# A change to a kernel

A Trainium2 kernel in Tile. Each change is traced through the code before it is run; then its result is given, and at the end why.

## The inputs

From the reference program:

~~~python
kernel_name = 'mk_adaln_d2_jaxref_r8_5f5e69'
~~~

The reference program's inputs, by name, type and shape:

~~~text
L0_attn_X: float32 [32, 256, 128]
L0_attn_W_q: float32 [128, 128]
L0_attn_W_k: float32 [128, 128]
L0_attn_W_v: float32 [128, 128]
L0_attn_b_q: float32 [128]
L0_attn_b_k: float32 [128]
L0_attn_b_v: float32 [128]
L0_ffn_w_gate: float32 [352, 128]
L0_ffn_w_up: float32 [352, 128]
L0_ffn_w_down: float32 [128, 352]
L0_c: float32 [32, 128]
L0_wmod: float32 [128, 768]
L1_attn_qkv_kernel: float32 [128, 384]
L1_attn_qkv_bias: float32 [1, 384]
L1_ffn_gate_w: float32 [8, 128]
L1_ffn_w1: float32 [8, 128, 704]
L1_ffn_w2: float32 [8, 704, 128]
L1_ffn_w3: float32 [8, 128, 704]
L1_c: float32 [32, 128]
L1_wmod: float32 [128, 768]
~~~

## The kernel

This version passes the check below. Parts that the changes do not touch are left out, as marked.

~~~python
import math
from collections import deque
from contextlib import ExitStack
import concourse.bass as bass
import concourse.tile as tile
from concourse import mybir
from concourse.masks import make_identity
from concourse._compat import with_exitstack
F32 = mybir.dt.float32
BF16 = mybir.dt.bfloat16
I32 = mybir.dt.int32
U32 = mybir.dt.uint32
AF = mybir.ActivationFunctionType
ALU = mybir.AluOpType
AX = mybir.AxisListType
PSUM = bass.MemoryType.PSUM
P = 128
D = 128
TPG = 4
GT = TPG * P
# ... lines 21 to 26 left out
class Steps:
    def __init__(self):
        self.todo = deque()
        self.n = 0
    def add(self, gen):
        self.todo.append(gen)
    def step(self):
        while self.todo:
            try:
                next(self.todo[0])
                return True
            except StopIteration:
                self.todo.popleft()
        return False
    def drain(self):
        while self.step():
            pass
@with_exitstack
def adaln_two_layers(ctx: ExitStack, tc: tile.TileContext, ins, out: bass.AP):
    nc = tc.nc
    X = ins["L0_attn_X"].flatten_outer_dims()
    NTOK = X.shape[0]
    NG = NTOK // GT
    NB = ins["L0_c"].shape[0]
    HID0 = ins["L0_ffn_w_gate"].shape[0]
    HCH = [(c, min(P, HID0 - c)) for c in range(0, HID0, P)]
# ... lines 53 to 55 left out
    HID1 = ins["L1_ffn_w1"].shape[2]
    NCH = 2 * HID1 // P
    PAIRS = [(a, b) for a in range(ACTIVE) for b in range(a + 1, ACTIVE)]
    NP = len(PAIRS)
    ST = 256
    NTILE = (NTOK + NP * (ST - 1)) // ST
    ROWS = NP * NTOK
    TOKEN, WEIGHT, RES, GATE, ROW = D, D + 1, D + 3, 2 * D + 3, 3 * D + 3
    NONE = 1 << 20
    HEADS, G, C = 16, 16, 8
    HPT = P // HEADS
    NPOS = HEADS * G
    SCALE0 = 1.0 / math.sqrt(D)
    SCALE1 = 1.0 / math.sqrt(2.0 * D)
    const = ctx.enter_context(tc.tile_pool(name="const", bufs=1))
    xpool = ctx.enter_context(tc.tile_pool(name="xres", bufs=1))
    ln = ctx.enter_context(tc.tile_pool(name="ln", bufs=3))
    dram = ctx.enter_context(tc.tile_pool(name="dram", bufs=1, space=bass.MemoryType.DRAM))
    def const_load(name, src, shape):
# ... lines 75 to 80 stand in the diff
    def mod_load(name, src, shape):
        t = mp.tile(shape, F32, tag=name, name=name)
        nc.sync.dma_start(t, src)
        return t
    c_sb = [mod_load(f"c{l}", ins[f"L{l}_c"], [NB, D]) for l in range(2)]
    wmod_sb = [mod_load(f"wmod{l}", ins[f"L{l}_wmod"], [D, 6 * D]) for l in range(2)]
    xg = []
    for g in range(NG):
        xg.append(xpool.tile([P, TPG, D], F32, tag=f"x{g}", name=f"x{g}"))
    def load_x(g):
        nc.sync.dma_start(xg[g], X[g * GT : (g + 1) * GT, :].rearrange("(i p) d -> p i d", p=P))
    load_x(0)
    wq = const_load("wq", ins["L0_attn_W_q"], [D, D])
    wk = const_load("wk", ins["L0_attn_W_k"], [D, D])
    wv = const_load("wv", ins["L0_attn_W_v"], [D, D])
    bq = const_load("bq", ins["L0_attn_b_q"].unsqueeze(1), [D, 1])
    bk = const_load("bk", ins["L0_attn_b_k"].unsqueeze(1), [D, 1])
    bv = const_load("bv", ins["L0_attn_b_v"].partition_broadcast(P), [P, D])
    for g in range(1, NG):
# ... lines 100 to 110 stand in the diff
    empty = mp.tile([P, ROW], F32, tag="empty", name="empty")
    nc.gpsimd.memset(empty, 0.0)
    nc.gpsimd.memset(empty[:, TOKEN : TOKEN + 1].bitcast(I32), NONE)
    for n in range(NP):
        nc.sync.dma_start(
            slots[n * NTOK : n * NTOK + ST, :].rearrange("(p n) c -> p n c", p=P),
            empty.unsqueeze(1).to_broadcast([P, ST // P, ROW]),
        )
    ident = const.tile([P, P], F32, tag="ident", name="ident")
    make_identity(nc, ident)
    mhalf = const.tile([P, TPG], F32, tag="mhalf", name="mhalf")
    nc.gpsimd.memset(mhalf, -0.5)
    modT = []
    for l in range(2):
        sc = mp.tile([NB, D], F32, tag=f"sc{l}", name=f"sc{l}")
        nc.scalar.activation(sc, c_sb[l], AF.Silu)
        pt = mps.tile([P, 512], F32, tag="mps", name=f"mps_t{l}")
        nc.tensor.transpose(pt[:, :NB], sc, ident[:NB, :NB])
        scT = mp.tile([D, NB], F32, tag=f"scT{l}", name=f"scT{l}")
        nc.vector.tensor_copy(scT, pt[:, :NB])
        pm = mps.tile([P, 512], F32, tag="mps", name=f"mps_m{l}")
        for k in range(6):
            nc.tensor.matmul(
                pm[:, k * NB : (k + 1) * NB],
# ... lines 135 to 139 left out
        m = const.tile([D, 6, NB], F32, tag=f"mod{l}", name=f"mod{l}")
        nc.vector.tensor_copy(m.rearrange("p k b -> p (k b)"), pm[:, : 6 * NB])
        for k in (1, 4):
            nc.vector.tensor_scalar_add(m[:, k, :], m[:, k, :], 1.0)
        for k in (2, 5):
            mag = mp.tile([D, NB], F32, tag=f"mag{l}{k}", name=f"mag{l}{k}")
            nc.scalar.activation(mag, m[:, k, :], AF.Abs)
            nc.vector.tensor_scalar_max(mag, mag, 0.25)
            sgn = mp.tile([D, NB], F32, tag=f"sgn{l}{k}", name=f"sgn{l}{k}")
            nc.vector.tensor_scalar(sgn, m[:, k, :], 0.0, 2.0, ALU.is_ge, ALU.mult)
            nc.vector.scalar_tensor_tensor(m[:, k, :], sgn, -1.0, mag, ALU.add, ALU.mult)
# ... lines 151 to 156 stand in the diff
        for i in range(TPG):
            nc.vector.bn_stats(st[:, i, :], x[:, i, :])
            nc.vector.bn_aggr(mv[:, i, :], st[:, i, :])
# ... lines 160 to 169 stand in the diff
        for i in range(TPG):
            nc.tensor.transpose(ps[:, i * P : (i + 1) * P], src(i), ident)
    def modulated(dst, ps, mod, k, g):
        for h in range(2):
            b = 2 * g + h
            nc.scalar.activation(
                dst[:, h * 256 : (h + 1) * 256],
                ps[:, h * 256 : (h + 1) * 256],
                AF.Identity,
                bias=mod[:, k, b : b + 1],
                scale=mod[:, k + 1, b : b + 1],
            )
    def gated(dst, src, mod, k, g):
        for h in range(2):
            b = 2 * g + h
            nc.scalar.activation(
                dst[:, h * 256 : (h + 1) * 256],
                src[:, h * 256 : (h + 1) * 256],
                AF.Copy,
                scale=mod[:, k, b : b + 1],
            )
    def spread(ps, col):
        nc.tensor.transpose(ps, col.to_broadcast([D, P]), ident)
    def run(preps, mains):
        for _ in preps(0):
            pass
        for g in range(len(xg)):
# ... lines 197 to 201 left out
            ahead.drain()
    with ExitStack() as ph:
        sb2 = ph.enter_context(tc.tile_pool(name="a_sb2", bufs=2))
        sb4 = ph.enter_context(tc.tile_pool(name="a_sb4", bufs=4))
        ps = ph.enter_context(tc.tile_pool(name="a_ps", bufs=4, space=PSUM))
        ps_s = ph.enter_context(tc.tile_pool(name="a_ps_s", bufs=2, space=PSUM))
        ps_t = ph.enter_context(tc.tile_pool(name="a_ps_t", bufs=2, space=PSUM))
        made = {}
        def a_prep(g):
            xn = layernorm(g, "a")
            yield
            pt = ps.tile([P, 512], F32, tag="ps", name=f"a_xt{g}")
            transposed(pt, lambda i: xn[:, i, :])
            hT = sb2.tile([D, GT], F32, tag="hT", name=f"a_hT{g}")
            modulated(hT, pt, modT[0], 0, g)
            yield
            pq = ps.tile([P, 512], F32, tag="ps", name=f"a_pq{g}")
            nc.tensor.matmul(pq, lhsT=wq, rhs=hT, start=True, stop=True)
            qT = sb2.tile([D, GT], F32, tag="qT", name=f"a_qT{g}")
            nc.vector.tensor_scalar_add(qT, pq, bq)
            pk = ps.tile([P, 512], F32, tag="ps", name=f"a_pk{g}")
            nc.tensor.matmul(pk, lhsT=wk, rhs=hT, start=True, stop=True)
            kT = sb2.tile([D, GT], F32, tag="kT", name=f"a_kT{g}")
            nc.scalar.activation(kT, pk, AF.Identity, bias=bk)
            yield
            pv = ps.tile([P, TPG, D], F32, tag="ps", name=f"a_pv{g}")
# ... lines 228 to 232 left out
        def a_main(g):
            qT, kT, v = made.pop(g)
            probs = []
# ... lines 236 to 261 left out
            av = ps.tile([P, 512], F32, tag="ps", name=f"a_av{g}")
            for h in range(2):
                pt = ps_t.tile([P, 2, 256], F32, tag="pt", name=f"a_pt{g}_{h}")
# ... lines 265 to 283 left out
            po = ps.tile([P, 512], F32, tag="ps", name=f"a_po{g}")
# ... lines 285 to 288 left out
    with ExitStack() as ph:
        wsb = ph.enter_context(tc.tile_pool(name="b_w", bufs=1))
        sb2 = ph.enter_context(tc.tile_pool(name="b_sb2", bufs=2))
        sb3 = ph.enter_context(tc.tile_pool(name="b_sb3", bufs=3))
        ps = ph.enter_context(tc.tile_pool(name="b_ps", bufs=4, space=PSUM))
        ps_g = ph.enter_context(tc.tile_pool(name="b_ps_g", bufs=2, space=PSUM))
        ps_u = ph.enter_context(tc.tile_pool(name="b_ps_u", bufs=2, space=PSUM))
        def fp4(pool, dst, src, n, p, tag, name):
            F = FP4_BLOCK
# ... lines 298 to 313 left out
        for which in ("gate", "up"):
            t = wsb.tile([D, HID0], F32, tag=f"w{which}T", name=f"w{which}T")
            pw = ps.tile([P, 512], F32, tag="ps", name=f"b_pw{which}")
# ... lines 317 to 328 left out
            pw = ps.tile([P, 512], F32, tag="ps", name=f"b_pwd{ci}")
            nc.tensor.transpose(pw[:cn, :D], wq4[:, c0 : c0 + cn], ident)
            nc.scalar.copy(wdT[:cn, ci, :], pw[:cn, :D])
        made, quantised = {}, {}
        def b_prep(g):
            xn = layernorm(g, "b")
            yield
            bc = ps.tile([P, 2, 2, D], F32, tag="ps", name=f"b_bc{g}")
# ... lines 337 to 339 left out
            hm = sb2.tile([P, TPG, D], F32, tag="hm", name=f"b_hm{g}")
            per_batch = lambda a: a.rearrange("p (b i) d -> p b i d", b=2)
# ... lines 342 to 353 left out
            pt = ps.tile([P, 512], F32, tag="ps", name=f"b_xt{g}")
            transposed(pt, lambda i: hq[:, i, :])
            hT = sb2.tile([D, GT], F32, tag="hT", name=f"b_hT{g}")
            nc.scalar.copy(hT, pt)
            made[g] = hT
        def b_main(g):
            hT = made.pop(g)
            hh = sb2.tile([P, TPG, HID0], F32, tag="hh", name=f"b_hh{g}")
            for i in range(TPG):
                tok = slice(i * P, (i + 1) * P)
# ... lines 364 to 367 left out
                sl = sb3.tile([P, HID0], F32, tag="sl", name=f"b_sl{g}_{i}")
# ... lines 369 to 380 left out
        def b_down(g):
            hq2 = quantised.pop(g)
            hq2T = sb2.tile([P, len(HCH), GT], F32, tag="hq2T", name=f"b_hq2T{g}")
            py = ps.tile([P, 512], F32, tag="ps", name=f"b_py{g}")
            for ci, (c0, cn) in enumerate(HCH):
                pt = ps.tile([P, 512], F32, tag="ps", name=f"b_pt{g}_{ci}")
                transposed(pt[:cn, :], lambda i: hq2[:, i, c0 : c0 + cn])
                nc.scalar.copy(hq2T[:cn, ci, :], pt[:cn, :])
            for ci, (c0, cn) in enumerate(HCH):
                nc.tensor.matmul(
                    py, lhsT=wdT[:cn, ci, :], rhs=hq2T[:cn, ci, :],
                    start=(ci == 0), stop=(ci == len(HCH) - 1),
                )
            oT = sb2.tile([D, GT], F32, tag="oT", name=f"b_oT{g}")
            gated(oT, py, modT[0], 5, g)
            po = ps.tile([P, 512], F32, tag="ps", name=f"b_po{g}")
            transposed(po, lambda i: oT[:, i * P : (i + 1) * P])
            xf = xg[g].rearrange("p i d -> p (i d)")
# ... lines 399 to 404 stand in the diff
        sb2 = ph.enter_context(tc.tile_pool(name="c_sb2", bufs=2))
        sb3 = ph.enter_context(tc.tile_pool(name="c_sb3", bufs=3))
        sb4 = ph.enter_context(tc.tile_pool(name="c_sb4", bufs=4))
        ps = ph.enter_context(tc.tile_pool(name="c_ps", bufs=1, space=PSUM))
        ps_s = ph.enter_context(tc.tile_pool(name="c_ps_s", bufs=3, space=PSUM))
        ps_o = ph.enter_context(tc.tile_pool(name="c_ps_o", bufs=1, space=PSUM))
        wr = dw.tile([NEXP, D], F32, tag="wr", name="wr")
        nc.sync.dma_start(wr, ins["L1_ffn_gate_w"])
        pw = ps.tile([P, 512], F32, tag="ps", name="d_pwr")
        nc.tensor.transpose(pw[:, :NEXP], wr, ident[:NEXP, :NEXP])
# ... lines 415 to 421 stand in the diff
        for n in range(NP):
            nc.gpsimd.memset(nxt[:, n : n + 1], float(n * NTOK))
        before_f = one.tile([P, P], F32, tag="before_f", name="before_f")
        nc.gpsimd.memset(before_f, 1.0)
        nc.gpsimd.affine_select(
            out=before_f, in_=before_f, compare_op=ALU.is_gt, fill=0.0, base=0,
            pattern=[[1, P]], channel_multiplier=-1,
# ... lines 429 to 434 stand in the diff
        R = 8
        NBK = TPG * 4
        NU = TPG * 2
        assert L == 2 * 2 * R and P == G * R == 4 * L
        identb = one.tile([P, P], BF16, tag="identb", name="identb")
        nc.vector.tensor_copy(identb, ident)
        pos = one.tile([P, G, R], F32, tag="pos", name="pos")
        nc.gpsimd.iota(
            pos, pattern=[[1, G], [G, R]], base=0, channel_multiplier=0, allow_small_or_imprecise_dtypes=True
        )
        posf = pos.rearrange("p g r -> p (g r)")
        pw = ps.tile([P, 512], F32, tag="ps", name="c_pos")
        nc.tensor.transpose(pw[:, :P], posf, ident)
        posp = one.tile([P, 1], F32, tag="posp", name="posp")
        nc.vector.tensor_copy(posp, pw[:, 0:1])
        mask_q = one.tile([P, 2, P], BF16, tag="mask_q", name="mask_q")
        mask_k = one.tile([P, 2, P], BF16, tag="mask_k", name="mask_k")
        for m, op in ((mask_q, ALU.is_gt), (mask_k, ALU.is_lt)):
            for j in range(2):
                nc.vector.tensor_scalar(m[:, j, :], posf, posp, MASKED, op, ALU.mult)
        VS = C + 1
        toks = []
        for i in range(2):
            t = one.tile([P, G, 2, L], F32, tag=f"tok{i}", name=f"tok{i}")
            nc.gpsimd.memset(t, 0.0)
            for col in (C, VS + C):
# ... lines 461 to 505 stand in the diff
            s = [ps_s.tile([P, 2, 512], F32, tag="s", name=f"c_s{g}_{n}_{j}") for j in range(2)]
            b0, b1 = 2 * n, 2 * n + 1
            for lane in range(4):
                rows = slice(lane * L, (lane + 1) * L)
                nc.tensor.matmul(
                    s[lane // 2][:, lane % 2, 0:256],
                    lhsT=qT[rows, b1, :], rhs=kT[rows, b0 : b1 + 1, :].rearrange("p b n -> p (b n)"),
                    start=True, stop=False,
                )
            for lane in range(4):
                rows = slice(lane * L, (lane + 1) * L)
                nc.tensor.matmul(
                    s[lane // 2][:, lane % 2, 256:384], lhsT=qT[rows, b0, :], rhs=kT[rows, b0, :],
                    start=False, stop=False,
                )
            for lane in range(4):
                nc.tensor.matmul(
                    s[lane // 2][:, lane % 2, 128:384], lhsT=identb,
                    rhs=mask_q.rearrange("p j n -> p (j n)"), start=False, stop=True,
                )
            for j in range(2):
                nc.vector.tensor_reduce(
                    mx[:, n, 2 * j : 2 * j + 2, :],
# ... lines 529 to 541 stand in the diff
            nc.vector.tensor_copy(mT, pt[: 4 * NBK, :P])
            for lane in range(4):
# ... lines 544 to 550 stand in the diff
                rows = slice(lane * L, (lane + 1) * L)
                nc.tensor.matmul(
                    s[lane // 2][:, lane % 2, 128:384],
                    lhsT=kT[rows, b0, :], rhs=qT[rows, b0 : b1 + 1, :].rearrange("p b n -> p (b n)"),
                    start=True, stop=False,
                )
            for lane in range(4):
                rows = slice(lane * L, (lane + 1) * L)
                nc.tensor.matmul(
                    s[lane // 2][:, lane % 2, 0:128], lhsT=kT[rows, b1, :], rhs=qT[rows, b1, :],
                    start=False, stop=False,
                )
            for lane in range(4):
                nc.tensor.matmul(
                    s[lane // 2][:, lane % 2, 0:256], lhsT=identb,
                    rhs=mask_k.rearrange("p j n -> p (j n)"), start=False, stop=True,
                )
            p = []
            for j in range(2):
                t = sb4.tile([P, 2, 384], F32, tag="p", name=f"c_p{g}_{n}_{j}")
                nc.scalar.activation(t, s[j][:, :, 0:384], AF.Exp, scale=SCALE1)
                p.append(t)
# ... lines 573 to 579 stand in the diff
                outs["po"] = ps_o.tile([P, 512], F32, tag="po", name=f"c_po{g}_{i}")
            po = outs["po"]
            c0 = e * 256
            for lane in range(4):
                rows = slice(lane * L, (lane + 1) * L)
                nc.tensor.matmul(
                    po[rows, c0 : c0 + 256], lhsT=v[:, b0, lane, :], rhs=p[lane // 2][:, lane % 2, 128:384],
                    start=True, stop=False,
                )
            for lane in range(4):
                rows = slice(lane * L, (lane + 1) * L)
                nc.tensor.matmul(
                    po[rows, c0 + 128 : c0 + 256], lhsT=v[:, b1, lane, :], rhs=p[lane // 2][:, lane % 2, 0:128],
                    start=False, stop=True,
                )
            if e == 1:
                if i == 0:
                    outs["o", g] = sb2.tile([P, TPG, G, L], F32, tag="o", name=f"c_o{g}")
                nc.vector.transpose(
# ... lines 599 to 619 stand in the diff
            per_batch = a.rearrange("p (b i) d -> p b i d", b=2)
            nc.vector.tensor_tensor(
# ... lines 622 to 757 stand in the diff
        sb4 = ph.enter_context(tc.tile_pool(name="d_sb4", bufs=4))
        ps = ph.enter_context(tc.tile_pool(name="d_ps", bufs=2, space=PSUM))
        ps_g = ph.enter_context(tc.tile_pool(name="d_ps_g", bufs=2, space=PSUM))
        ps_u = ph.enter_context(tc.tile_pool(name="d_ps_u", bufs=2, space=PSUM))
        ps_y = ph.enter_context(tc.tile_pool(name="d_ps_y", bufs=1, space=PSUM))
        steps = {}
        for k, of in ((0, 0), (1, 1)):
            steps[k] = [PAIRS[n][of] - PAIRS[n - 1][of] for n in range(1, NP)]
        coef = one.tile([1, 4, NP - 1], F32, tag="coef", name="coef")
        for k in range(2):
            for n in range(NP - 1):
                nc.gpsimd.memset(coef[:, 1 + k, n : n + 1], float(steps[k][n]))
        number = one.tile([1, NTILE], F32, tag="number", name="number")
# ... lines 771 to 773 left out
        base = one.tile([1, NP], F32, tag="base", name="base")
        for n in range(NP):
            nc.gpsimd.memset(base[:, n : n + 1], float(n * NTOK - (ST - 1)))
        start = one.tile([1, NP], F32, tag="start", name="start")
        nc.vector.tensor_scalar(start, base, float(ST - 1), None, ALU.add)
        full = one.tile([1, NP], F32, tag="full", name="full")
# ... lines 780 to 810 left out
        toldi = one.tile([1, NTILE, 4], I32, tag="toldi", name="toldi")
        nc.vector.tensor_copy(toldi, told)
        parts = []
        for c in range(NCH):
            lo, hi, here = c * P, (c + 1) * P, []
            while lo < hi:
                e = lo // HID1
                end = min(hi, (e + 1) * HID1)
                here.append((e, lo - c * P, end - c * P, lo == e * HID1, end == (e + 1) * HID1))
                lo = end
            parts.append(here)
        w1d, w3d, w2d = ins["L1_ffn_w1"], ins["L1_ffn_w3"], ins["L1_ffn_w2"].flatten_outer_dims()
        SP = mybir.EngineType.SP
        never = "made on the chip from counts of tokens, within these bounds for any counts"
        def value(n, k, most):
            return nc.values_load(
                toldi[0:1, n, k : k + 1], engines=[SP], min_val=0, max_val=most,
                skip_runtime_bounds_check_because=never,
            )
# ... lines 830 to 836 stand in the diff
            wd = sb2.tile([P, NCH, D], F32, tag="wd", name=f"d_wd{n}")
            ex = [value(n, 1 + k, ACTIVE - 1) for k in range(2)]
            for dst, src in ((wg, w1d), (wu, w3d)):
                for k in range(2):
                    nc.sync.dma_start(
                        dst[:, k * HID1 : (k + 1) * HID1],
                        src[bass.ds(ex[k], 1), :, :].rearrange("e d h -> (e d) h"),
                    )
            for k in range(2):
                lo, end = k * HID1, (k + 1) * HID1
                while lo < end:
                    r0 = lo % P
                    hi = min(end, lo + P - r0) if r0 or end - lo < P else lo + (end - lo) // P * P
                    of = w2d[bass.ds(ex[k] * HID1 + (lo - k * HID1), hi - lo), :]
                    if hi - lo > P:
                        nc.sync.dma_start(wd[:, lo // P : hi // P, :], of.rearrange("(c p) d -> p c d", p=P))
                    else:
                        nc.sync.dma_start(wd[r0 : r0 + hi - lo, lo // P, :], of)
                    lo = hi
            made[n] = sl, wg, wu, wd
        def turn(n):
            sl = made[n][0]
            pt = ps.tile([P, ST], F32, tag="ps", name=f"d_st{n}")
            for b in range(ST // P):
                nc.tensor.transpose(pt[:, b * P : (b + 1) * P], sl[:, b, 0:D], ident)
            hT = sb2.tile([D, ST], F32, tag="sT", name=f"d_sT{n}")
            nc.vector.tensor_copy(hT, pt)
            outs[n] = hT
        def tile_of(n):
            sl, wg, wu, wd = made.pop(n)
            hT = outs.pop(n)
            y = [ps_y.tile([P, ST // P, D], F32, tag=f"y{k}", name=f"d_y{n}_{k}") for k in range(2)]
            def down(cs, h):
# ... lines 870 to 876 left out
            before = None
            for c0 in range(0, NCH, 2):
# ... lines 879 to 895 left out
                before = cs, h
# ... lines 897 to 942 left out
~~~

## The check

Each version is built for the chip and then run in the instruction-level simulator with its race detector on. The run must end, and the outputs must be finite and agree with the reference within bounds. A version can fail by a data race, a semaphore race, a deadlock, NaN or inf, wrong values, a read of memory that it has not written, or a refusal by the build. The simulator fills memory that was never written with NaN and refuses most reads of bytes that still belong to an earlier tile. Tile gives a tile its slot at its first write; tiles of one tag take their slots in the order in which the code first writes them, while other ready work may be reordered; a deadlock over slots is found when the kernel is built. The race detector takes semaphore waits and drains, with what follows from them, as order. Queue order serves between TensorE's matmuls and transposes, except in the row-tile case below; on another engine it does not order a compute instruction's write after an earlier compute instruction's read, whatever the distance. It also counts as data races, when nothing orders them, two engines on one PSUM bank and 32-partition quadrant, reads included; two matmuls from different row tiles of one tiling mode into one bank and quadrant; and two Pool instructions in which different Q7 cores both read or both write the same 16 partitions, the cores being counted from each operand's start partition. A wait on an engine's compute instruction covers its earlier compute instructions. Most reads of SBUF or PSUM bytes last written under another tensor's name are refused, padding included.

## Change 1, to the kernel above

~~~diff
--- before.py
+++ after.py
@@ -75,6 +75,8 @@
         t = const.tile(shape, F32, tag=name, name=name)
         nc.sync.dma_start(t, src)
         return t
+    raw_in = ctx.enter_context(ExitStack())
+    raw = raw_in.enter_context(tc.tile_pool(name="raw", bufs=1))
     mod_in = ctx.enter_context(ExitStack())
     mp = mod_in.enter_context(tc.tile_pool(name="mod", bufs=1))
     mps = mod_in.enter_context(tc.tile_pool(name="modps", bufs=2, space=PSUM))
@@ -100,11 +102,12 @@
         load_x(g)
     ffn_raw = {}
     for which in ("gate", "up"):
-        t = const.tile([P, len(HCH), D], F32, tag=f"wraw{which}", name=f"wraw{which}")
+        t = raw.tile([P, len(HCH), D], F32, tag=f"wraw{which}", name=f"wraw{which}")
         for ci, (c0, cn) in enumerate(HCH):
             nc.sync.dma_start(t[:cn, ci, :], ins[f"L0_ffn_w_{which}"][c0 : c0 + cn, :])
         ffn_raw[which] = t
-    ffn_raw["down"] = const_load("wrawdown", ins["L0_ffn_w_down"], [D, HID0])
+    ffn_raw["down"] = raw.tile([D, HID0], F32, tag="wrawdown", name="wrawdown")
+    nc.sync.dma_start(ffn_raw["down"], ins["L0_ffn_w_down"])
     wqkv = const_load("wqkv", ins["L1_attn_qkv_kernel"], [D, 3 * D])
     bqkv = const_load("bqkv", ins["L1_attn_qkv_bias"][0].partition_broadcast(P), [P, 3 * D])
     slots = dram.tile([ROWS, ROW], F32, name="slots")
@@ -151,6 +154,8 @@
         modT.append(m)
     mod_in.close()
     def layernorm(g, tag):
+        return normalized(g, tag, *moments(g, tag))
+    def moments(g, tag):
         x = xg[g]
         st = ln.tile([P, TPG, 6], F32, tag="st", name=f"st{tag}{g}")
         mv = ln.tile([P, TPG, 2], F32, tag="mv", name=f"mv{tag}{g}")
@@ -160,10 +165,24 @@
         rstd = ln.tile([P, TPG], F32, tag="rstd", name=f"rstd{tag}{g}")
         nc.vector.tensor_scalar_add(rstd, mv[:, :, 1], LN_EPS)
         nc.gpsimd.tensor_tensor(rstd, rstd, mhalf, ALU.pow)
+        return mv, rstd
+    def normalized(g, tag, mv, rstd):
+        x = xg[g]
         xn = ln.tile([P, TPG, D], F32, tag="xn", name=f"xn{tag}{g}")
         for i in range(TPG):
             nc.vector.tensor_scalar(
                 xn[:, i, :], x[:, i, :], mv[:, i, 0:1], rstd[:, i : i + 1], ALU.subtract, ALU.mult
+            )
+        return xn
+    def scaled(g, tag, mv, rstd):
+        x = xg[g]
+        nmean = ln.tile([P, TPG], F32, tag="nmean", name=f"nmean{tag}{g}")
+        nc.gpsimd.tensor_tensor(nmean, mv[:, :, 0], rstd, ALU.mult)
+        nc.gpsimd.tensor_scalar(nmean, nmean, -1.0, None, ALU.mult)
+        xn = ln.tile([P, TPG, D], F32, tag="xn", name=f"xn{tag}{g}")
+        for i in range(TPG):
+            nc.scalar.activation(
+                xn[:, i, :], x[:, i, :], AF.Identity, bias=nmean[:, i : i + 1], scale=rstd[:, i : i + 1]
             )
         return xn
     def transposed(ps, src):
@@ -399,6 +418,7 @@
             nc.vector.tensor_tensor(xf, xf, po, ALU.add)
         run(b_prep, b_main)
         b_down(NG - 1)
+    raw_in.close()
     dw = ctx.enter_context(tc.tile_pool(name="d_w", bufs=1))
     with ExitStack() as ph:
         one = ph.enter_context(tc.tile_pool(name="c_one", bufs=1))
@@ -415,7 +435,9 @@
         wrT = one.tile([D, NEXP], F32, tag="wrT", name="wrT")
         nc.vector.tensor_copy(wrT, pw[:, :NEXP])
         E = ACTIVE
-        later = one.tile([P, TPG, E], F32, tag="later", name="later")
+        BATCHES = [list(range(b, min(b + 3, NG - 1))) for b in range(0, NG - 1, 3)] + [[NG - 1]]
+        NT = max(map(len, BATCHES)) * TPG
+        later = one.tile([P, NT, E], F32, tag="later", name="later")
         for e in range(E):
             nc.gpsimd.memset(later[:, :, e : e + 1], float(E - 1 - e))
         nxt = dw.tile([P, NP], F32, tag="nxt", name="nxt")
@@ -429,6 +451,14 @@
         )
         before_b = one.tile([P, P], BF16, tag="before_b", name="before_b")
         nc.vector.tensor_copy(before_b, before_f)
+        zeros_b = one.tile([P, (NT + 1) * NP], BF16, tag="zeros_b", name="zeros_b")
+        nc.gpsimd.memset(zeros_b, 0.0)
+        gates = dram.tile([NB, D], F32, name="gates")
+        pw = ps.tile([P, 512], F32, tag="ps", name="d_pgate")
+        nc.tensor.transpose(pw[:NB, :D], modT[1][:, 5, :], ident)
+        gateT = one.tile([NB, D], F32, tag="gateT", name="gateT")
+        nc.vector.tensor_copy(gateT, pw[:NB, :D])
+        nc.sync.dma_start(gates[:, :], gateT)
         ones_b = one.tile([P, P], BF16, tag="ones_b", name="ones_b")
         nc.gpsimd.memset(ones_b, 1.0)
         L = 32
@@ -461,45 +491,48 @@
                 nc.gpsimd.memset(t[:, :, 1, col : col + 1], 1.0)
             toks.append(t)
         made, outs = {}, {}
-        def c_prep(g):
-            xn = layernorm(g, "c")
-            yield
+        split = lambda a: a.rearrange("p (g t c) -> p g t c", g=G, t=3)
+        def c_start(g):
+            made[g] = {"mom": moments(g, "c")}
+        def c_norm(g):
+            m = made[g]
+            m["xn"] = scaled(g, "c", *m["mom"])
+        def c_turn(g):
+            m = made[g]
             pt = ps.tile([P, 512], F32, tag="ps", name=f"c_xt{g}")
-            transposed(pt, lambda i: xn[:, i, :])
-            hT = sb2.tile([D, GT], F32, tag="hT", name=f"c_hT{g}")
-            modulated(hT, pt, modT[1], 0, g)
-            yield
-            qkT = sb3.tile([P, 2, NBK, P], F32, tag="qkT", name=f"c_qkT{g}")
-            qT, kT = qkT[:, 0, :, :], qkT[:, 1, :, :]
-            v = sb3.tile([P, NBK, 4, L], F32, tag="v", name=f"c_v{g}")
-            made[g] = qT, kT, v
-            for i in range(TPG):
-                pq = ps.tile([P, 512], F32, tag="ps", name=f"c_pq{g}_{i}")
-                nc.tensor.matmul(
-                    pq[:, : 3 * D], lhsT=hT[:, i * P : (i + 1) * P], rhs=wqkv, start=True, stop=True
-                )
-                split = lambda a: a.rearrange("p (g t c) -> p g t c", g=G, t=3)
-                tok = toks[i % 2]
-                src, bias = split(pq[:, : 3 * D]), split(bqkv)
-                nc.vector.tensor_tensor(tok[:, :, 0, 0:C], src[:, :, 0, :], bias[:, :, 0, :], ALU.add)
-                nc.vector.tensor_tensor(
-                    tok[:, :, 1, 0 : 2 * VS].rearrange("p g (t c) -> p g t c", t=2)[:, :, :, 0:C],
-                    src[:, :, 1:3, :], bias[:, :, 1:3, :], ALU.add,
-                )
-                for t in range(2):
-                    nc.vector.transpose(
-                        qkT[:, t, 4 * i : 4 * (i + 1), :].rearrange("p h (g r) -> p g h r", g=G),
-                        tok[:, :, t, :],
-                    )
-                yield
-                pt = ps.tile([P, 4, P], F32, tag="ps", name=f"c_pv{g}_{i}")
-                for j in range(4):
-                    nc.tensor.transpose(pt[:, j, :], kT[:, 4 * i + j, :], ident)
-                nc.scalar.copy(v[:, 4 * i : 4 * (i + 1), :, :].rearrange("p j l c -> p j (l c)"), pt)
-                yield
+            transposed(pt, lambda i: m["xn"][:, i, :])
+            m["hT"] = sb2.tile([D, GT], F32, tag="hT", name=f"c_hT{g}")
+            modulated(m["hT"], pt, modT[1], 0, g)
+            m["qkT"] = sb3.tile([P, 2, NBK, P], F32, tag="qkT", name=f"c_qkT{g}")
+            m["q"], m["k"] = m["qkT"][:, 0, :, :], m["qkT"][:, 1, :, :]
+            m["v"] = sb3.tile([P, NBK, 4, L], F32, tag="v", name=f"c_v{g}")
+        def c_qkv(g, i):
+            m = made[g]
+            pq = ps.tile([P, 512], F32, tag="ps", name=f"c_pq{g}_{i}")
+            nc.tensor.matmul(
+                pq[:, : 3 * D], lhsT=m["hT"][:, i * P : (i + 1) * P], rhs=wqkv, start=True, stop=True
+            )
+            tok = toks[i % 2]
+            src, bias = split(pq[:, : 3 * D]), split(bqkv)
+            nc.vector.tensor_tensor(tok[:, :, 0, 0:C], src[:, :, 0, :], bias[:, :, 0, :], ALU.add)
+            nc.vector.tensor_tensor(
+                tok[:, :, 1, 0 : 2 * VS].rearrange("p g (t c) -> p g t c", t=2)[:, :, :, 0:C],
+                src[:, :, 1:3, :], bias[:, :, 1:3, :], ALU.add,
+            )
+            for t in range(2):
+                nc.vector.transpose(
+                    m["qkT"][:, t, 4 * i : 4 * (i + 1), :].rearrange("p h (g r) -> p g h r", g=G),
+                    tok[:, :, t, :],
+                )
+        def c_v(g, i):
+            m = made[g]
+            pt = ps.tile([P, 4, P], F32, tag="ps", name=f"c_pv{g}_{i}")
+            for j in range(4):
+                nc.tensor.transpose(pt[:, j, :], m["k"][:, 4 * i + j, :], ident)
+            nc.scalar.copy(m["v"][:, 4 * i : 4 * (i + 1), :, :].rearrange("p j l c -> p j (l c)"), pt)
         def maxima(u):
             g, n = u
-            qT, kT, _ = made[g]
+            qT, kT = made[g]["q"], made[g]["k"]
             if n == 0:
                 outs["mx", g] = sb2.tile([P, NU, 4, 3], F32, tag="mx", name=f"c_mx{g}")
             mx = outs["mx", g]
@@ -529,13 +562,16 @@
                     s[j][:, :, 0:384].rearrange("p l (b n) -> p l b n", n=P),
                     AX.X, ALU.max, negate=True,
                 )
-        def spread_maxima(g):
+        def gather_maxima(g):
             mx = outs.pop(("mx", g))
-            qT = made[g][0]
             m = sb2.tile([P, 4, NU, 2], F32, tag="m", name=f"c_m{g}")
             lanes = mx.rearrange("p n l b -> p l n b")
             nc.vector.tensor_copy(m[:, :, :, 0], lanes[:, :, :, 2])
             nc.vector.tensor_tensor(m[:, :, :, 1], lanes[:, :, :, 0], lanes[:, :, :, 1], ALU.min)
+            outs["m", g] = m
+        def spread_maxima(g):
+            m = outs.pop(("m", g))
+            qT = made[g]["q"]
             pt = ps.tile([P, 512], F32, tag="ps", name=f"c_pm{g}")
             nc.tensor.transpose(pt[: 4 * NBK, :P], m.rearrange("p l n b -> p (l n b)"), ident)
             mT = sb2.tile([4 * NBK, P], F32, tag="mT", name=f"c_mT{g}")
@@ -544,7 +580,7 @@
                 nc.sync.dma_start(qT[lane * L + C : lane * L + C + 1, :, :], mT[lane * NBK : (lane + 1) * NBK, :])
         def probs(u):
             g, n = u
-            qT, kT, _ = made[g]
+            qT, kT = made[g]["q"], made[g]["k"]
             s = [ps_s.tile([P, 2, 512], F32, tag="s", name=f"c_t{g}_{n}_{j}") for j in range(2)]
             b0, b1 = 2 * n, 2 * n + 1
             for lane in range(4):
@@ -573,7 +609,7 @@
             return p
         def values(u, p):
             g, n = u
-            v = made[g][2]
+            v = made[g]["v"]
             i, e = n // 2, n % 2
             b0, b1 = 2 * n, 2 * n + 1
             if e == 0:
@@ -599,21 +635,22 @@
                     outs["o", g][:, i, :, :].rearrange("p g c -> p (g c)"),
                     po.rearrange("p (h g r) -> p g h r", h=4, g=G),
                 )
-        def c_post(g):
+        def c_ratio(g):
             made.pop(g)
             o = outs.pop(("o", g))
             rs = sb2.tile([P, TPG, G], F32, tag="rs", name=f"c_rs{g}")
             nc.vector.reciprocal(rs, o[:, :, :, VS + C])
             a = sb2.tile([P, TPG, D], F32, tag="a", name=f"c_a{g}")
-            yield
             for i in range(TPG):
-                nc.vector.tensor_tensor(
+                nc.gpsimd.tensor_tensor(
                     a[:, i, :].rearrange("p (g c) -> p g c", c=C),
                     o[:, i, :, VS : VS + C],
                     rs[:, i, :].unsqueeze(2).to_broadcast([P, G, C]),
                     ALU.mult,
                 )
-            yield
+            outs["a", g] = a
+        def c_add(g):
+            a = outs.pop(("a", g))
             bc = ps.tile([P, 2, D], F32, tag="ps", name=f"c_bc{g}")
             for h in range(2):
                 spread(bc[:, h, :], modT[1][:, 2, 2 * g + h : 2 * g + h + 1])
@@ -622,136 +659,193 @@
                 per_batch, per_batch, bc.unsqueeze(2).to_broadcast([P, 2, TPG // 2, D]), ALU.mult
             )
             nc.gpsimd.tensor_tensor(xg[g], xg[g], a, ALU.add)
-            yield
-            yield from route(g)
-        def route(g):
-            xn = layernorm(g, "d")
-            rows = sb2.tile([P, TPG, ROW], F32, tag="rows", name=f"d_rows{g}")
+        sb_r = ph.enter_context(tc.tile_pool(name="c_rows", bufs=5))
+        toward, batch_of = {}, {}
+        for groups in BATCHES:
+            for g in groups:
+                batch_of[g] = groups
+        def d_start(g):
+            toward[g] = {"mom": moments(g, "d")}
+            rows = toward[g]["rows"] = sb_r.tile([P, TPG, ROW], F32, tag="rows", name=f"d_rows{g}")
             nc.gpsimd.iota(
                 rows[:, :, TOKEN : TOKEN + 1].bitcast(I32), pattern=[[P, TPG], [0, 1]], base=g * GT,
                 channel_multiplier=1,
             )
             nc.gpsimd.tensor_copy(rows[:, :, RES : RES + D], xg[g])
-            yield
-            bc = ps.tile([P, 2, 2, D], F32, tag="ps", name=f"d_bc{g}")
             for h in range(2):
-                for k in range(2):
-                    spread(bc[:, h, k, :], modT[1][:, 4 - k, 2 * g + h : 2 * g + h + 1])
-            hm = rows[:, :, 0:D]
-            per_batch = lambda a: a.rearrange("p (b i) d -> p b i d", b=2)
-            for k, op in ((0, ALU.mult), (1, ALU.add)):
-                nc.vector.tensor_tensor(
-                    per_batch(hm),
-                    per_batch(xn if k == 0 else hm),
-                    bc[:, :, k, :].unsqueeze(2).to_broadcast([P, 2, TPG // 2, D]),
-                    op,
-                )
-            yield
-            bc = ps.tile([P, 2, D], F32, tag="ps", name=f"d_gb{g}")
-            for h in range(2):
-                spread(bc[:, h, :], modT[1][:, 5, 2 * g + h : 2 * g + h + 1])
-            nc.scalar.copy(
-                per_batch(rows[:, :, GATE : GATE + D]), bc.unsqueeze(2).to_broadcast([P, 2, TPG // 2, D])
-            )
-            yield
+                nc.sync.dma_start(
+                    rows[:, 2 * h : 2 * h + 2, GATE : GATE + D],
+                    gates[2 * g + h : 2 * g + h + 1, :].unsqueeze(1).to_broadcast([P, 2, D]),
+                )
+        def d_norm(g):
+            toward[g]["xn"] = scaled(g, "d", *toward[g]["mom"])
+        def d_turn(g):
+            m = toward[g]
             pt = ps.tile([P, 512], F32, tag="ps", name=f"d_xt{g}")
-            transposed(pt, lambda i: rows[:, i, 0:D])
-            hT = sb2.tile([D, GT], F32, tag="hT", name=f"d_hT{g}")
-            nc.scalar.copy(hT, pt)
-            yield
+            transposed(pt, lambda i: m["xn"][:, i, :])
+            m["hT"] = sb2.tile([D, GT], F32, tag="hT", name=f"d_hT{g}")
+            modulated(m["hT"], pt, modT[1], 3, g)
+        def d_logits(g):
+            m = toward[g]
+            n = batch_of[g].index(g)
+            if n == 0:
+                outs["lg"] = sb2.tile([P, NT, E], F32, tag="lg", name=f"d_lg{g}")
             pl = ps.tile([P, TPG, E], F32, tag="ps", name=f"d_pl{g}")
             for i in range(TPG):
                 nc.tensor.matmul(
-                    pl[:, i, :], lhsT=hT[:, i * P : (i + 1) * P], rhs=wrT[:, :E], start=True, stop=True
-                )
-            small = lambda n, w, t=F32: sb2.tile([P, TPG, w], t, tag=n, name=f"d_{n}{g}")
-            per_token = lambda a: a.to_broadcast([P, TPG, E])
-            mx, pr, z = small("mxr", 1), small("pr", E), small("z", 1)
-            nc.vector.tensor_reduce(mx, pl, AX.X, ALU.max)
-            nc.vector.tensor_tensor(pr, pl, per_token(mx), ALU.subtract)
-            nc.scalar.activation(pr, pr, AF.Exp)
-            yield
+                    pl[:, i, :], lhsT=m["hT"][:, i * P : (i + 1) * P], rhs=wrT[:, :E], start=True, stop=True
+                )
+            m["lg"] = outs["lg"]
+            nc.scalar.copy(outs["lg"][:, n * TPG : (n + 1) * TPG, :], pl)
+        def d_back(g):
+            m = toward[g]
+            pt = ps.tile([P, TPG, D], F32, tag="ps", name=f"d_ht{g}")
+            for i in range(TPG):
+                nc.tensor.transpose(pt[:, i, :], m["hT"][:, i * P : (i + 1) * P], ident)
+            nc.scalar.copy(m["rows"][:, :, 0:D], pt)
+        def small(g, n, w, t=F32):
+            full = sb2.tile([P, NT, w], t, tag=f"r_{n}", name=f"d_{n}{g}")
+            return full[:, : len(batch_of[g]) * TPG, :]
+        def d_probs(g):
+            m = toward[g]
+            nt = len(batch_of[g]) * TPG
+            m["per"] = per = lambda a: a.to_broadcast([P, nt, E])
+            lg = m["lg"][:, :nt, :]
+            mx = small(g, "mx", 1)
+            m["pr"] = small(g, "pr", E)
+            nc.vector.tensor_reduce(mx, lg, AX.X, ALU.max)
+            nc.vector.tensor_tensor(m["pr"], lg, per(mx), ALU.subtract)
+            nc.scalar.activation(m["pr"], m["pr"], AF.Exp)
+        def d_rank(g):
+            m = toward[g]
+            pr, z = m["pr"], small(g, "z", 1)
             nc.vector.tensor_reduce(z, pr, AX.X, ALU.add)
             nc.vector.reciprocal(z, z)
-            nc.vector.tensor_tensor(pr, pr, per_token(z), ALU.mult)
-            rank = small("rank", E)
-            nc.vector.tensor_copy(rank, later)
+            nc.vector.tensor_tensor(pr, pr, m["per"](z), ALU.mult)
+            rank = m["rank"] = small(g, "rank", E)
+            nc.vector.tensor_copy(rank, later[:, : len(batch_of[g]) * TPG, :])
             for d in range(1, E):
-                ge = small(f"ge{d}", E - d)
+                ge = small(g, f"ge{d}", E - d)
                 nc.vector.tensor_tensor(ge, pr[:, :, : E - d], pr[:, :, d:], ALU.is_ge)
                 nc.vector.tensor_tensor(rank[:, :, : E - d], rank[:, :, : E - d], ge, ALU.subtract)
                 nc.vector.tensor_tensor(rank[:, :, d:], rank[:, :, d:], ge, ALU.add)
-            sel = small("sel", E)
-            nc.vector.tensor_scalar(sel, rank, 1.5, None, ALU.is_lt)
-            cw = small("cw", E)
-            nc.vector.tensor_tensor(cw, sel, pr, ALU.mult)
-            tot = small("tot", 1)
+        def d_choose(g):
+            m = toward[g]
+            sel, cw, tot = small(g, "sel", E), small(g, "cw", E), small(g, "tot", 1)
+            nc.vector.tensor_scalar(sel, m["rank"], 1.5, None, ALU.is_lt)
+            nc.vector.tensor_tensor(cw, sel, m["pr"], ALU.mult)
             nc.vector.tensor_reduce(tot, cw, AX.X, ALU.add)
             nc.vector.reciprocal(tot, tot)
-            nc.vector.tensor_tensor(cw, cw, per_token(tot), ALU.mult)
-            yield
-            pair, wa, wb = small("pair", NP), small("wa", NP), small("wb", NP)
+            nc.vector.tensor_tensor(cw, cw, m["per"](tot), ALU.mult)
+            m["sel"], m["cw"] = sel, cw
+        def d_pair(g):
+            m = toward[g]
+            sel, cw, nt = m["sel"], m["cw"], len(batch_of[g]) * TPG
+            pair, wa, wb = small(g, "pair", NP), small(g, "wa", NP), small(g, "wb", NP)
             n = 0
             for e in range(E - 1):
-                m = E - 1 - e
-                to = slice(n, n + m)
-                first = lambda a: a[:, :, e : e + 1].to_broadcast([P, TPG, m])
+                k = E - 1 - e
+                to = slice(n, n + k)
+                first = lambda a: a[:, :, e : e + 1].to_broadcast([P, nt, k])
                 nc.vector.tensor_tensor(pair[:, :, to], sel[:, :, e + 1 :], first(sel), ALU.mult)
                 nc.vector.tensor_tensor(wa[:, :, to], pair[:, :, to], first(cw), ALU.mult)
                 nc.vector.tensor_tensor(wb[:, :, to], pair[:, :, to], cw[:, :, e + 1 :], ALU.mult)
-                n += m
-            for k, w in enumerate((wa, wb)):
-                nc.vector.tensor_reduce(rows[:, :, WEIGHT + k : WEIGHT + k + 1], w, AX.X, ALU.add)
-            pairb = small("pairb", NP, BF16)
-            nc.vector.tensor_copy(pairb, pair)
-            sums = sb2.tile([P, TPG + 1, NP], BF16, tag="sums", name=f"d_sums{g}")
-            nc.vector.memset(sums[:, 0, :], 0.0)
+                n += k
+            m["pairb"] = small(g, "pairb", NP, BF16)
+            nc.vector.tensor_copy(m["pairb"], pair)
+            m["pair"], m["wa"], m["wb"] = pair, wa, wb
+        def d_count(g):
+            m = toward[g]
+            nt = len(batch_of[g]) * TPG
+            w = [small(g, f"w{k}", 1) for k in range(2)]
+            for k, of in enumerate((m["wa"], m["wb"])):
+                nc.vector.tensor_reduce(w[k], of, AX.X, ALU.add)
+                for n, of_g in enumerate(batch_of[g]):
+                    nc.gpsimd.tensor_copy(
+                        toward[of_g]["rows"][:, :, WEIGHT + k : WEIGHT + k + 1], w[k][:, n * TPG : (n + 1) * TPG, :]
+                    )
+            pn = ps.tile([P, NT + 1, NP], F32, tag="ps", name=f"d_pn{g}")
+            pairb = m["pairb"]
+            flat = lambda a: a.rearrange("p i n -> p (i n)")
+            nc.tensor.matmul(flat(pn[:, : nt + 1, :]), lhsT=ones_b, rhs=zeros_b[:, : (nt + 1) * NP], start=True, stop=False)
+            nc.tensor.matmul(flat(pn[:, :nt, :]), lhsT=before_b, rhs=flat(pairb), start=False, stop=False)
+            for i in range(nt):
+                nc.tensor.matmul(
+                    pn[:, i + 1 : nt + 1, :], lhsT=ones_b,
+                    rhs=pairb[:, i : i + 1, :].to_broadcast([P, nt - i, NP]), start=False, stop=(i == nt - 1),
+                )
+            m["pn"] = pn
+        def d_place(g):
+            m = toward[g]
+            groups = batch_of[g]
+            nt = len(groups) * TPG
+            at = sb2.tile([P, NT + 1, NP], F32, tag="at", name=f"d_at{g}")
+            nc.vector.tensor_tensor(
+                at[:, : nt + 1, :], m["pn"][:, : nt + 1, :], nxt.unsqueeze(1).to_broadcast([P, nt + 1, NP]), ALU.add
+            )
+            nc.vector.tensor_copy(nxt, at[:, nt, :])
+            nc.vector.tensor_tensor(m["wa"], at[:, :nt, :], m["pair"], ALU.mult)
+            where = small(g, "where", 1)
+            nc.vector.tensor_reduce(where, m["wa"], AX.X, ALU.add)
+            index = small(g, "index", 1, U32)
+            nc.vector.tensor_copy(index, where)
+            for n, of_g in enumerate(groups):
+                for i in range(TPG):
+                    nc.gpsimd.indirect_dma_start(
+                        slots[:, :], bass.IndirectOffsetOnAxis(ap=index[:, n * TPG + i, :], axis=0),
+                        toward[of_g]["rows"][:, i, :], None,
+                    )
+            for of_g in groups:
+                toward.pop(of_g)
+        LAG = NU + 2
+        beside = [[[], []] for _ in range(NU)]
+        def put(n, k, lead, piece, *more):
+            beside[n][k].append((lead, piece, more))
+        put(0, 0, -1, gather_maxima)
+        put(0, 1, -1, spread_maxima)
+        put(0, 1, 1, c_start)
+        put(1, 0, 1, c_norm)
+        put(1, 1, 1, c_turn)
+        for i in range(TPG):
+            put(2 + i, 0, 1, c_qkv, i)
+            put(3 + i, 1, 1, c_v, i)
+        put(6, 0, -2, c_ratio)
+        put(7, 0, -2, c_add)
+        put(1, 1, -3, d_start)
+        put(2, 1, -3, d_norm)
+        put(6, 0, -3, d_turn)
+        put(7, 0, -3, d_logits)
+        put(7, 1, -3, d_back)
+        for n, k, lead, piece in (
+            (0, 1, -4, d_probs), (1, 0, -4, d_rank), (6, 1, -4, d_choose), (7, 1, -4, d_pair),
+            (0, 0, -5, d_count), (1, 0, -5, d_place),
+        ):
+            put(n, k, lead, lambda g, piece=piece: piece(g) if g == batch_of[g][-1] else None)
+        def pieces(n, k):
+            for lead, piece, more in beside[n % NU][k]:
+                g = n // NU + lead
+                if 0 <= g < NG:
+                    piece(g, *more)
+        with tc.manual_schedule(engines={mybir.EngineType.PE, mybir.EngineType.DVE, mybir.EngineType.Activation}):
+            c_start(0)
+            c_norm(0)
+            c_turn(0)
             for i in range(TPG):
-                nc.vector.tensor_tensor(sums[:, i + 1, :], sums[:, i, :], pairb[:, i, :], ALU.add)
-            pn = ps.tile([P, TPG + 1, NP], F32, tag="ps", name=f"d_pn{g}")
-            flat = lambda a: a.rearrange("p i n -> p (i n)")
-            nc.tensor.matmul(flat(pn), lhsT=ones_b, rhs=flat(sums), start=True, stop=False)
-            nc.tensor.matmul(flat(pn[:, :TPG, :]), lhsT=before_b, rhs=flat(pairb), start=False, stop=True)
-            at = sb2.tile([P, TPG + 1, NP], F32, tag="at", name=f"d_at{g}")
-            nc.vector.tensor_tensor(at, pn, nxt.unsqueeze(1).to_broadcast([P, TPG + 1, NP]), ALU.add)
-            nc.vector.tensor_copy(nxt, at[:, TPG, :])
-            nc.vector.tensor_tensor(wa, at[:, :TPG, :], pair, ALU.mult)
-            where = small("where", 1)
-            nc.vector.tensor_reduce(where, wa, AX.X, ALU.add)
-            index = small("index", 1, U32)
-            nc.vector.tensor_copy(index, where)
-            yield
-            for i in range(TPG):
-                nc.gpsimd.indirect_dma_start(
-                    slots[:, :], bass.IndirectOffsetOnAxis(ap=index[:, i, :], axis=0), rows[:, i, :], None
-                )
-                yield
-        for _ in c_prep(0):
-            pass
-        LAG = NU + 2
-        beside = Steps()
-        units = [(g, n) for g in range(NG) for n in range(NU)]
-        before = None
-        for n in range(len(units) + LAG + 1):
-            if n < len(units):
-                if n % NU == 0:
-                    beside.drain()
-                    if n // NU + 1 < NG:
-                        beside.add(c_prep(n // NU + 1))
-                maxima(units[n])
-                if n % NU == NU - 1:
-                    spread_maxima(n // NU)
-            now = None
-            if LAG <= n < len(units) + LAG:
-                now = units[n - LAG], probs(units[n - LAG])
-            if before is not None:
-                values(*before)
-                if before[0][1] == NU - 1:
-                    beside.add(c_post(before[0][0]))
-            before = now
-            beside.step()
-            beside.step()
-        beside.drain()
+                c_qkv(0, i)
+                c_v(0, i)
+            units = [(g, n) for g in range(NG) for n in range(NU)]
+            before = None
+            for n in range((NG + 5) * NU + 2):
+                if n < len(units):
+                    maxima(units[n])
+                pieces(n, 0)
+                now = None
+                if LAG <= n < len(units) + LAG:
+                    now = units[n - LAG], probs(units[n - LAG])
+                if before is not None:
+                    values(*before)
+                before = now
+                pieces(n, 1)
     with ExitStack() as ph:
         one = ph.enter_context(tc.tile_pool(name="d_one", bufs=1))
         sb2 = ph.enter_context(tc.tile_pool(name="d_sb2", bufs=2))
@@ -830,7 +924,7 @@
         made, outs = {}, {}
         def load(n):
             r = value(n, 0, ROWS - ST)
-            sl = sb2.tile([P, ST // P, ROW], F32, tag="slot", name=f"d_slot{n}")
+            sl = sb4.tile([P, ST // P, ROW], F32, tag="slot", name=f"d_slot{n}")
             nc.sync.dma_start(sl, slots[bass.ds(r, ST), :].rearrange("(b p) c -> p b c", p=P))
             wg = sb2.tile([D, 2 * HID1], F32, tag="wg", name=f"d_wg{n}")
             wu = sb2.tile([D, 2 * HID1], F32, tag="wu", name=f"d_wu{n}")
~~~

### Trace

1. Hunks in order.
 - `raw` pool: opened after const/ln/dram and before `mod`.
 - `wrawgate`, `wrawup` and `wrawdown` move from `const` to `raw`.
 - `layernorm` splits into `moments` and `normalized`. `scaled` is new, using Pool and ScalarE, tag `nmean`, `ln` bufs=3.
 - `raw_in.close()` comes after the b phase, before `d_w`.
 - `later` grows to NT token blocks. `zeros_b` is new, as are DRAM `gates` and `gateT`.
 - c_prep, c_post and route become separate pieces, with `made[g]` a dict and routing batched by `BATCHES`.
 - New tags are `rows` (bufs=5), `lg`, `r_*`, `at`. PSUM tiles `d_pl`, `d_ht`, `d_pn`, `c_pm`, `c_bc` and others share tag `ps`.
 - The beat table `beside` runs under `tc.manual_schedule` for PE, DVE and Activation.
 - Slot loads in the d phase move from `sb2` to `sb4`.

2. Is the `raw` pool closed in legal order and read only while open? `mod_in.close()` follows its opening, and the a and b phases close their own stacks. `raw_in.close()` then finds it on top, before `dw` is entered. The raw weights' readers are in the b block, partly left out; no printed later line names `ffn_raw`. Closed.

3. Is `scaled` legal and equal? `nmean` = mean·rstd, then times -1, on Pool, all in SBUF. ScalarE computes scale·x+bias, which gives x·rstd − mean·rstd, with [P,1] operands. `d_turn` applies `modulated(..., modT[1], 3, g)`, so bias is row 3 and scale row 4, as the removed code did with `4 - k`. `d_back` transposes that back to token order into `rows[:, :, 0:D]`. Values agree.

4. Who writes all of `rows` before the scatter? TOKEN by iota, RES by a Pool copy, GATE by DMAs from `gates`, columns 0:D by `d_back`, WEIGHT and WEIGHT+1 by Pool in `d_count`. ROW = 3D+4 ends at column 387: 0..127, 128, 129..130, 131..258, 259..386. The last column, 387, depends on ROW: `ROW = 3 * D + 3` is the width, so there are 387 columns, 0..386. All are written. Does `gates` hold data? `gateT` is copied from the transpose of `modT[1][:, 5, :]`, and the DMA writes it under the tracked name `gates`.

5. Does the position count hold? `zeros_b` with start=True opens all nt+1 blocks. `before_b` adds the in-block prefix with start=False. For i, `ones_b` adds block i's totals to blocks i+1..nt. With nt=12, block 12 receives all twelve totals, and `nxt` copies `at[:, nt, :]`. For nt=4 the same lines use 5 blocks. The PSUM rule that the first matmul of an accumulation group carries `first_mm` and the rest do not is kept. Counts are right.

6. Slots of `qkT` and `v` (bufs=3). At q = n//8, `c_qkv` of group q+1 first writes at beat 2. The last probs of group q−2 run at n = 8(q−2)+7+10 = 8q+1. Its values run at 8q+2, before the first `c_v` at beat 3, half 1. Three slots suffice.

7. `o` and `mx`. Group g's last values are at 8g+18, that is q=g+2 beat 2, and `c_ratio` comes at beat 6. `gather_maxima` of g comes at q=g+1 beat 0, after the last maxima at 8g+7. `spread_maxima` follows in half 1, and the first probs of g are at 8g+10. The orders are good.

8. PSUM space in phase c: `c_ps` has bufs=1, one bank. `ps_s` holds 3 tiles of `[P, 2, 512]` F32, two banks each, making six. `ps_o` holds one. All eight banks are in use, so tag `ps` has exactly one slot. Does any `ps` tile stay live across another's first write while the engines are held in written order? Most pieces write and evacuate within themselves: `c_turn` (PE, then ScalarE), `c_qkv` (PE, then DVE), `c_v`, `c_add`, `d_logits`, `d_back`. `d_count` does not. It ends with `m["pn"] = pn`, and the reader is the `tensor_tensor` in `d_place`.

9. Places: `(0, 0, -5, d_count), (1, 0, -5, d_place)`. Between them, at beat 0 half 1, stands `put(0, 1, -1, spread_maxima)`, which takes `pt = ps.tile(... name=f"c_pm{g}")`. Run by hand for q = n//NU:
 - q=0 and q=4: `d_count` would need g=−5 and −1, so it does not run.
 - q=5 and q=6 with a first batch [0,1,2]: g=0 and 1 are not last, so the lambda returns None.
 - q=7, n=56: g=2 is the last of [0,1,2], so `d_count(2)` writes `d_pn2`. In the same beat `spread_maxima` has g=6, which runs if NG ≥ 7.
 - q = NG+4, the last: g=NG−1 is counted, but `spread_maxima` would need g=NG+3, which is filtered.

10. Follow n=56 with NG ≥ 7. PE order: `d_pn2` matmuls, the probs and values matmuls, then the `c_pm6` transpose. That transpose needs the single `ps` slot, which is free only after `d_pn2`'s reader, the DVE add in `d_place(2)` at n=57. DVE order: at n=56 half 1, `nc.vector.tensor_copy(mT, pt[: 4 * NBK, :P])` reads `c_pm6`; at n=57 come the maxima reductions and then `d_place`. So the transpose waits for the add, the add stands behind the mT copy, and the mT copy waits for the transpose. With DVE under `manual_schedule`, the add cannot move ahead. That is a closed cycle over the slot.

11. Does NG reach 7? NG = NTOK // GT. With NG=4 the batches are [0,1,2],[3], `spread_maxima` stops at g=3, and the cycle never forms; NG=5 and 6 likewise escape. With 8 the batches are [0,1,2],[3,4,5],[6],[7], and with 16 five triples and [15]; both meet step 10 at n=56. The `rows` pool of 5 slots serves a fifth group in flight, since `d_start(4)` at q=7 follows `d_place(2)`. That has a use only for NG ≥ 5 and points to a larger NG.

12. Remaining places. `hT` (bufs=2): c_turn at beat 1 and d_turn at beat 6 alternate, and each is consumed by beat 5 and by beat 7. `xn` (bufs=3) lives from (2,1) to (6,0), and the `c_norm` tile from (1,0) to (1,1). `lg` and `r_*` with two slots: single-group batches follow one q apart, and d_place at the next q's beat 1 precedes that q's `d_pair` at beat 7. The `sb4` slot change only lengthens the ring; `sb4` is declared in that phase.

13. Weighing. Arithmetic, coverage of `rows` and the other rings close. The riskiest access is `d_pn` held across `c_pm` in a one-slot PSUM tag. With more than six groups it is certain on the fixed order and would be met when the kernel is built, before any value is computed. With four groups it would not arise and the kernel would likely pass. The forecast is a slot deadlock, with the token count as the main doubt.

Verdict before the run: it deadlocks (chance of passing: 33 in 100).

### Result

The version deadlocked.

~~~text
DeadlockException: Deadlock detected!
Tile d_rows5_7807 (needed by I-7808, InstIota from kernel.py::670) is waiting for a slot of tag 'rows' of pool 'c_rows' (bufs=5); all of that tag's slots are held by d_rows0_5221, d_rows1_5716, d_rows2_6210, d_rows3_6727, d_rows4_7313.
Tile c_pm6_7174 (needed by I-7175, InstMatmult from kernel.py::576) is waiting for a slot of tag 'ps' of pool 'c_ps' (bufs=1); all of that tag's slots are held by d_pn2_7132.
If the tiles on a line above must be live at the same time, raise bufs= for their tag or give some of them another tag.
  line 1033, in kernel: with _tile.TileContext(nc) as tc:
~~~

## Trying a fix

Step 10 found it: `c_pm6` waits for the one `ps` slot of `c_ps`, held by `d_pn2`, whose reader follows the `mT` copy. The `d_rows5` line is downstream: `d_start(5)` needs a `rows` slot that `d_place(2)` frees. `d_count` must come after `spread_maxima`.

~~~diff
--- before.py
+++ after.py
@@ -819,5 +819,5 @@
         for n, k, lead, piece in (
             (0, 1, -4, d_probs), (1, 0, -4, d_rank), (6, 1, -4, d_choose), (7, 1, -4, d_pair),
-            (0, 0, -5, d_count), (1, 0, -5, d_place),
+            (0, 1, -5, d_count), (1, 0, -5, d_place),
         ):
             put(n, k, lead, lambda g, piece=piece: piece(g) if g == batch_of[g][-1] else None)
~~~

`spread_maxima` was put first in beat 0, half 1, so `c_pm` is now copied out before `d_pn` takes the slot. Up to `d_place` only `ps_s` and `ps_o` tiles are written in PSUM. `rows` then needs at most five slots, and `d_probs` of a following batch uses the second slot of its two-slot tags. The remaining risk is a fault that the build deadlock hid: a race, a read of unwritten bytes or wrong routing values in the new pieces. Chance of passing: 80 in 100.

The patched version passed the check.

The run confirms that the deadlock is gone and no other fault shows in the check; the patched version was not run on a chip. It cures the slot cycle, keeps every new piece and gives up only the earlier place of `d_count`. Two statements need correcting. "`d_count` must come after `spread_maxima`" is too strong: reading `pn` before that piece would also do. "only `ps_s` and `ps_o` tiles" names one pool too many: `d_place(2)` precedes the next `values`, so only `ps_s` tiles come between.

## Why change 1 failed

The deciding rule comes from the check's statement: tiles of one tag are first written in the order of the code, and a slot must be free by then. The change adds `manual_schedule`, which keeps PE, DVE and Activation in written order, so a reader placed later cannot move ahead to free it. Before the change, `route` wrote `pn` and read it into `at` with no `yield` between, so no other piece's `ps` tile came between them.

On a chip. The build stops while the instructions are being ordered, so no program exists and nothing reaches a chip.

The trace in hindsight. Steps 8 to 10 decided it: one `ps` slot, `pn` left open across `spread_maxima`, and the cycle at n=56.

Step 4 says "ROW = 3D+4 ends at column 387"; `ROW` is `3 * D + 3` = 387, columns 0 to 386, as the same step then finds.

Step 9 calls q = NG+4 the last. `range((NG + 5) * NU + 2)` runs two beats into q = NG+5, where `d_count` would need g=NG and does not run; its conclusion is unchanged.

Step 11's doubt about the token count is settled: `c_pm6` exists, so NG is at least 7. Its inference from five `rows` slots was a guess: in written order `d_place(2)` comes before `d_start(4)`, so only four groups' `rows` are in use at once. Step 2 rested partly on left-out lines of the b block. Step 11 did not foresee `rows` in the message; it noted that `d_start(4)` follows `d_place(2)`, without saying that the scatters there release the slots. Step 1 lists `rows` and `at` as new tags, but the removed `route` already drew both from `sb2`; `rows` moved to a pool of its own and `at` grew. The pass of the patched version bears out that the other rings, which steps 6, 7 and 12 found sound, build without a deadlock.

To carry over. When pieces are interleaved by a table under a fixed engine order, check each tile kept open from one piece to another, in PSUM or SBUF, against the tiles of the same tag first written between them, including pieces of other groups. If they need more slots than the tag has, and the use that would free one stands behind work that waits for the new tile, the order cannot be built.
